# A change to a kernel

A Trainium2 kernel in raw Bass. Each change is traced through the code before it is run; then its result is given, and at the end why.

## The inputs

From the reference program:

~~~python
kernel_name = 'mk_adj_preln_d4_adj_r2_cc2d4e'
~~~

The reference program's inputs, by name, type and shape:

~~~text
x: float32 [8, 1024, 128]
adj: float32 [8, 1024, 1024]
L0_gnn_eps: float32 [1]
L0_gnn_W1: float32 [128, 256]
L0_gnn_b1: float32 [256]
L0_gnn_W2: float32 [256, 128]
L0_gnn_b2: float32 [128]
L1_gnn_W: float32 [128, 128]
L1_gnn_b: float32 [128]
L2_gnn_W_q: float32 [128, 128]
L2_gnn_W_k: float32 [128, 128]
L2_gnn_W_v: float32 [128, 128]
L2_gnn_W_e: float32 [8, 1]
L2_gnn_W_o: float32 [128, 128]
L3_gnn_W: float32 [4, 128, 128]
L3_gnn_w1: float32 [4, 128]
L3_gnn_b1: float32 [4]
L3_gnn_w2: float32 [4, 128]
L3_gnn_b2: float32 [4]
L3_gnn_alpha: float32 [4]
L3_gnn_bias: float32 [4, 128]
~~~

## The kernel

This version passes the check below. Parts that the changes do not touch are left out, as marked.

~~~python
from contextlib import ExitStack
import numpy as np
import concourse.bass as bass
from concourse import mybir
F32 = mybir.dt.float32
BF16 = mybir.dt.bfloat16
I32 = mybir.dt.int32
ALU = mybir.AluOpType
ACT = mybir.ActivationFunctionType
AX = mybir.AxisListType
P = 128
MASKED = -1.0e30
PENALTY = 1.0e9
LN_EPS = 1e-5
TINY = 1e-20
LEAK = 0.2
def graph_layers(nc, x_in, adj, eps0, W1, b1, W2, b2, Wg, bg, Wq, Wk, Wv, We, Wo,
                 W3, w31, b31, w32, b32, alpha, bias3, out, scratch, shifts):
    NB, N, D = x_in.shape
    T = N // P
    C1 = W1.shape[1] // P
    H = We.shape[0]
    HD = D // H
    H3 = W3.shape[0]
    HALF = 512
    NH = N // HALF
    PARTS = 3
    KS = 6 * HD
    RING = 8
    SCALE = float(HD) ** -0.5
    assert D == P and C1 * P == W1.shape[1] and NH == 2 and (T * H + T + T * H3) % RING == 0 and H == 8 and T == 8
    HT = T // 2
    TILES = T * H + T + T * H3
    uses, count = {}, [0] * 4
    def use(unit, *key):
        uses[key] = (unit, count[unit])
        count[unit] += 1
# ... lines 38 to 51 left out
    DIRECT = 2
    MAX_ORDER = [0, 2, 3, 4, 1, 5, 6, 7]
    for h in range(H):
        for i, t in enumerate(MAX_ORDER):
            use((h * T + i + 2) % 4, "max", h, t)
        if h == 5:
            use(2, "maxT", 0)
    use(3, "maxT", 1)
    FOLDS = 6
# ... lines 61 to 90 left out
    for t in range(T):
        use(2 + t % 2, "tail", t)
    with ExitStack() as ctx:
        def sb(name, shape, dt=F32):
            return ctx.enter_context(nc.sbuf_tensor(name, shape, dt))
        def sem(name):
            return ctx.enter_context(nc.semaphore(name))
        U = [ctx.enter_context(nc.psum_tensor(f"U{i}", [P, N], F32)) for i in range(4)]
        ident = sb("ident", [P, P])
        identB = sb("identB", [P, P], BF16)
        identE = sb("identE", [P, P])
        w1 = sb("w1", [P, C1 * P])
        w2 = sb("w2", [P, C1, P])
        b1c = sb("b1c", [P, C1])
        b2r = sb("b2r", [P, P])
        bgr = sb("bgr", [P, P])
        wT = sb("wT", [P, 5, P])
        w3 = sb("w3", [P, H3, P])
        b3r = sb("b3r", [P, H3, P])
        u12 = sb("u12", [P, 2, H3])
        col = sb("col", [P, 64])
        epsc, wec, b31c, b32c, alc = col[:, 0:1], col[:, 1:1 + H], col[:, 10:10 + H3], col[:, 14:14 + H3], col[:, 18:18 + H3]
        oneE, one, wabs, wpos, oma, mhalf = col[:, 22:23], col[:, 23:24], col[:, 24:24 + H], col[:, 32:32 + H], col[:, 40:40 + H3], col[:, 48:48 + T]
        wneg = col[:, 56:56 + H]
        signf = sb("signf", [P, H])
        signi = sb("signi", [P, H], I32)
        adjN = sb("adjN", [P, T, N])
        adjB = adjN[:, :, :].rearrange("p t n -> p (t n)").bitcast(BF16).rearrange("p (t n) -> p t n", t=T)
        mask0 = sb("mask0", [P, N], BF16)
        maskN = [mask0[:, :]] + [adjB[:, t - 1, 0:N] for t in range(1, T)]
        adjT = sb("adjT", [P, T, N])
        pm = sb("pm", [P, 2 * 2 * N])
        hb = pm[:, :].rearrange("p (t c) -> p t c", t=T)
        m0 = sb("m0", [P, N])
        stacks = sb("stacks", [P, 2 * H * N], BF16)
        qs = stacks[:, 0:H * N].rearrange("p (h n) -> p h n", h=H)
        ks = stacks[:, H * N:].rearrange("p (h n) -> p h n", h=H)
        s32 = stacks[:, :].bitcast(F32)
        vals = s32[:, 0:T * H3 * P].rearrange("p (t h d) -> p t h d", t=T, h=H3)
        numT = s32[:, T * H3 * P:].rearrange("p (h n) -> p h n", h=H3)
        ring = sb("ring", [P, RING, N])
        hid = ring[:, 0:C1, :]
        flat = ring[:, :, :].rearrange("p k n -> p (k n)")
        folds = flat.bitcast(BF16).rearrange("p (s k n) -> p s k n", s=2, k=RING)
        wnat = flat[:, 0:5 * P].rearrange("p (k d) -> p k d", k=5)
        w3v = flat[:, N:2 * N].rearrange("p (k h d) -> p k h d", k=2, h=H3)
        utmp = flat[:, 2 * N:2 * N + H3 * P].rearrange("p (h d) -> p h d", h=H3)
        misc = sb("misc", [P, 3 * N])
        parts = misc[:, :].bitcast(BF16).rearrange("p (s k n) -> p s k n", s=2, k=PARTS)
        rho = misc[:, 0:2 * N].rearrange("p (h n) -> p h n", h=2)
        tail = misc[:, :].rearrange("p (k c) -> p k c", c=HALF)
        va = sb("va", [P, T, H, 32])
        denS = va[:, :, :, :].rearrange("p t h c -> p (t h c)").rearrange("p (h n) -> p h n", h=H3)
        xin = sb("xin", [P, T, P])
# ... lines 145 to 148 left out
        caT = sb("caT", [P, N])
        drep = m0[:, :].rearrange("p (t h c) -> p t h c", t=T, h=H3)
        st = sb("st", [P, T, 6])
        mv = sb("mv", [P, T, 2])
# ... lines 153 to 174 left out
        plain_sum = sem("plain_sum")
        mask_ready = sem("mask_ready")
        x_loaded = sem("x_loaded")
        x_taken = sem("x_taken")
        x_based = sem("x_based")
        x_stored = sem("x_stored")
        x_final = sem("x_final")
        full = [sem(f"full{i}") for i in range(4)]
        free = [sem(f"free{i}") for i in range(4)]
        own_stats = sem("own_stats")
        own_main = sem("own_main")
        own_tail = sem("own_tail")
        elu_part = sem("elu_part")
        passed = sem("passed")
        relu_neg = sem("relu_neg")
        mneg_ready = sem("mneg_ready")
        ln_var = sem("ln_var")
        ln_rstd = sem("ln_rstd")
        ln_coef = sem("ln_coef")
        h_ready = sem("h_ready")
        deg_ok = sem("deg_ok")
        parts_own = sem("parts_own")
        parts_ready = sem("parts_ready")
        parts_out = sem("parts_out")
        stacked0 = [sem(f"stacked0_{h}") for h in range(H)]
        stacked = sem("stacked")
        folded = sem("folded")
        shift_out = sem("shift_out")
        shift_in = [sem(f"shift_in{c}") for c in range(2)]
        ones_row = sem("ones_row")
        m0_ready = sem("m0_ready")
        pm_ready = sem("pm_ready")
        pm_used = sem("pm_used")
        mixed = sem("mixed")
        drep_ready = sem("drep_ready")
        weights = sem("weights")
        tile_used = sem("tile_used")
        f2_part = sem("f2_part")
        f2_max = sem("f2_max")
        f2_mid = sem("f2_mid")
        tjdj = sem("tjdj")
        amrep_ready = sem("amrep_ready")
        d_ready = sem("d_ready")
        k_ready = sem("k_ready")
        hb_ready = sem("hb_ready")
        elu_ready = sem("elu_ready")
        elu_sum = sem("elu_sum")
        N_W = 20
        OWN_STATS, OWN_MAIN, OWN_TAIL = 4 + T + 4, 37, 2 * T
        block = ctx.enter_context(nc.Block())
        def wait_full(eng, b, *key):
            u, n = uses[key]
            eng.wait_ge(full[u], b * count[u] + n + 1)
            return U[u]
        def wait_free(b, *key):
            u, n = uses[key]
            nc.tensor.wait_ge(free[u], b * count[u] + n + 1)
            return U[u]
        def wait_read(eng, b, *key):
            u, n = uses[key]
            eng.wait_ge(free[u], b * count[u] + n + 2)
        def wait_fold(eng, b, h, step):
            eng.wait_ge(folded, b * FOLDS * H + fold_order.index((h, step)) + 1)
        def apart(eng):
            eng.sem_inc(passed, 1)
        def freed(ins, *key):
            return ins.then_inc(free[uses[key][0]], 1)
        def filled(ins, *key):
            return ins.then_inc(full[uses[key][0]], 1)
# ... lines 244 to 246 left out
        def row(ap):
            return ap.partition_broadcast(P)
        def graphs(eng, prologue, main, between, epilogue):
            prologue()
            with eng.Fori(0, NB - 1) as b:
                main(b, True)
                between(b)
            main(NB - 1, False)
            epilogue(NB - 1)
        BETWEEN = [("agg", 0), ("tail", 0), ("agg", 1), ("agg", 2), ("tail", 1), ("agg", 3), ("tail", 2), ("agg", 4), ("agg", 5),
# ... lines 257 to 259 left out
        def _(sp):
            n = 0
            def load(dst, src):
                nonlocal n
                n += 1
                sp.dma_start(dst, src).then_inc(w_in, 16)
            def load_adj(b):
                for t in range(T):
                    sp.dma_start(adjN[:, t, :], adj_v[bass.ds(b, 1), t].rearrange("a p m -> (a p) m")).then_inc(adj_in[t], 16)
            def load_x(b):
                sp.dma_start(xin[:, :, :], x_v[bass.ds(b, 1)].rearrange("a p t d -> (a p) t d")).then_inc(x_loaded, 16)
            load_x(0)
            load_adj(0)
            load(w1[:, :], W1)
            load(w2[:, :, :], W2.rearrange("(c p) n -> p c n", p=P))
            for c in range(C1):
                load(b1c[:, c:c + 1], b1[c * P:(c + 1) * P].unsqueeze(1))
            load(b2r[:, :], row(b2))
            load(bgr[:, :], row(bg))
            for i, w in enumerate((Wg, Wq, Wk, Wv, Wo)):
                load(wnat[:, i, :], w)
            load(w3[:, :, :], W3.rearrange("h f o -> f h o"))
            load(b3r[:, :, :].rearrange("p h o -> p (h o)"), row(bias3.rearrange("h o -> (h o)")))
            load(w3v[:, 0, :, :].rearrange("p h o -> p (h o)"), row(w31.rearrange("h o -> (h o)")))
            load(w3v[:, 1, :, :].rearrange("p h o -> p (h o)"), row(w32.rearrange("h o -> (h o)")))
            load(epsc, row(eps0))
            load(wec, row(We.rearrange("h o -> (h o)")))
            load(b31c, row(b31))
            load(b32c, row(b32))
            load(alc, row(alpha))
            assert n == N_W
            def main(b, more):
                wait_read(sp, b, "q")
                apart(sp)
                wait_read(sp, b, "k")
                for h in range(H):
                    for s, dst in enumerate((qs, ks)):
                        sp.dma_start(dst[0:HD, h, :], parts[h * HD:(h + 1) * HD, s, 0, :]).then_inc(stacked0[h], 16)
                for s in range(2):
                    sp.wait_ge(parts_ready, b * 2 + s + 1)
                    sp.dma_start(scratch[s].rearrange("k r n -> r k n"), parts[:, s, :, :]).then_inc(parts_out, 16)
                sp.wait_ge(parts_out, b * 32 + 32)
                for s, dst in ((0, qs), (1, ks)):
                    src = scratch[s].rearrange("k (h d) n -> k d h n", h=H)
                    order = (0, 0, 0, 1, 1, 2) if s == 0 else (0, 1, 2, 0, 1, 0)
                    for i, k in enumerate(order):
                        if i:
                            sp.dma_start(dst[i * HD:(i + 1) * HD, :, :], src[k]).then_inc(stacked, 16)
                for c in range(2):
                    wait_read(sp, b, "maxT", c)
                    sp.dma_start(shifts[c * 4 * N:(c + 1) * 4 * N].rearrange("(k p) -> k p", p=P), mrow[:, c, :]).then_inc(shift_out, 16)
                    sp.wait_ge(shift_out, b * 32 + 16 * c + 16)
                    sp.dma_start(qs[KS:KS + 1, 4 * c:4 * c + 4, :].rearrange("a h n -> a (h n)"),
                                 shifts[c * 4 * N:(c + 1) * 4 * N].unsqueeze(0)).then_inc(shift_in[c], 16)
                if more:
                    for t in MAX_ORDER[-4:]:
                        wait_read(sp, b, "max", H - 1, t)
                        apart(sp)
                    load_adj(b + 1)
                    sp.wait_ge(x_taken, b + 1)
                    apart(sp)
                    load_x(b + 1)
            def store(b):
                sp.wait_ge(x_final, b * T + T)
                apart(sp)
                sp.dma_start(out_v[bass.ds(b, 1)].rearrange("a p t d -> (a p) t d"), hb[:, :, 0:P]).then_inc(x_stored, 16)
            graphs(sp, lambda: None, main, store, store)
            sp.wait_ge(x_stored, NB * 16)
        @block.gpsimd
        def _(pool):
            nc.gpsimd.memset(ident[:, :], 0.0).then_inc(setup_pool, 1)
            nc.gpsimd.memset(one, 1.0).then_inc(setup_pool, 1)
            nc.gpsimd.memset(mhalf, -0.5).then_inc(setup_pool, 1)
            pool.wait_ge(setup_pool, 3)
            nc.gpsimd.affine_select(out=ident[:, :], in_=ident[:, :], compare_op=ALU.not_equal, fill=1.0,
                                    base=0, pattern=[[-1, P]], channel_multiplier=1).then_inc(setup_pool, 1)
            pool.wait_ge(setup_pool, 4)
            pool.wait_ge(w_in, 16 * N_W)
            def norm(b, k):
                for half in range(2):
                    c = slice(half * HT, half * HT + HT)
                    pool.wait_ge(ln_var, b * 8 + 2 * k + half + 1)
                    nc.gpsimd.tensor_tensor(rstd[:, c], ve[:, c], mhalf[:, c], ALU.pow).then_inc(ln_rstd, 1)
            def stats(b):
                norm(b, 0)
                pool.wait_ge(deg_ok, b * 2 + 1)
                nc.gpsimd.tensor_tensor(dpos, degc, mhalf, ALU.pow).then_inc(deg_ok, 1)
                pool.wait_ge(h_ready, b * 4 * T + T)
                nc.gpsimd.tensor_tensor(xin[:, :, :], xin[:, :, :], b2r[:, :].unsqueeze(1).to_broadcast([P, T, P]), ALU.add).then_inc(x_based, 1)
            def main(b, more):
                norm(b, 1)
                norm(b, 2)
                for s, (name, src) in enumerate((("q", tmpT), ("k", m0))):
                    wait_read(pool, b, name)
                    nc.gpsimd.tensor_tensor(src[:, :], src[:, :], parts[:, s, 0, :], ALU.subtract).then_inc(parts_own, 1)
                    pool.wait_ge(parts_own, b * 4 + 2 * s + 1)
                    apart(pool)
                    nc.gpsimd.tensor_copy(parts[:, s, 1, :], src[:, :]).then_inc(parts_own, 1)
                    pool.wait_ge(parts_own, b * 4 + 2 * s + 2)
                    nc.gpsimd.tensor_tensor(parts[:, s, 2, :], src[:, :], parts[:, s, 1, :], ALU.subtract).then_inc(parts_ready, 1)
                pool.wait_ge(parts_ready, b * 2 + 2)
                apart(pool)
                nc.gpsimd.memset(ks[KS:KS + 1, :, :], 1.0).then_inc(ones_row, 1)
                pool.wait_ge(ones_row, b + 1)
                for j in range(T):
                    if j:
                        pool.wait_ge(pm_ready, b * T + j)
                    else:
                        pool.wait_ge(parts_ready, b * 2 + 2)
                    apart(pool)
                    nc.gpsimd.tensor_scalar(m0[:, :], adjT[:, j, :], 0.0, MASKED, ALU.is_equal, ALU.mult).then_inc(m0_ready, 1)
                    pool.wait_ge(m0_ready, b * T + j + 1)
                    if j >= 2:
                        pool.wait_ge(pm_used, b * T + j - 1)
                    s = (j % 2) * 2 * N
                    nc.gpsimd.tensor_tensor(pm[:, s:s + N], m0[:, :], adjT[:, j, :], ALU.add)
                    nc.gpsimd.tensor_tensor(pm[:, s + N:s + 2 * N], m0[:, :], adjT[:, j, :], ALU.subtract).then_inc(pm_ready, 1)
                norm(b, 3)
                pool.wait_ge(f2_part, b + 1)
                apart(pool)
                nc.gpsimd.partition_all_reduce(f2x, f2p, P, bass.bass_isa.ReduceOp.max).then_inc(f2_max, 1)
                pool.wait_ge(h_ready, b * 4 * T + 4 * T)
                pool.wait_ge(pm_used, b * T + T)
                for t in range(T):
                    nc.gpsimd.tensor_tensor(hb[:, t, :].rearrange("p (h d) -> p h d", h=H3), b3r[:, :, :],
                                            hN[:, t, :].unsqueeze(1).to_broadcast([P, H3, P]), ALU.add).then_inc(hb_ready, 1)
                if more:
                    stats(b + 1)
            def elu_sums(b, t):
                o = 3 * (t % 2)
                pool.wait_ge(elu_ready, b * T + t + 1)
                nc.gpsimd.tensor_tensor(tail[:, o, :], tail[:, o + 1, :], tail[:, o + 2, :], ALU.add).then_inc(elu_part, 1)
                pool.wait_ge(elu_part, b * 2 * T + 2 * t + 1)
                nc.gpsimd.tensor_tensor(tail[:, o, 0:2 * P], tail[:, o, 0:2 * P], tail[:, o, 2 * P:4 * P], ALU.add).then_inc(elu_part, 1)
                pool.wait_ge(elu_part, b * 2 * T + 2 * t + 2)
                nc.gpsimd.tensor_tensor(tail[:, o, 0:P], tail[:, o, 0:P], tail[:, o, P:2 * P], ALU.add).then_inc(elu_sum, 1)
            def between(b):
                for t in range(T):
                    elu_sums(b, t)
                pool.wait_ge(x_stored, b * 16 + 16)
            graphs(pool, lambda: stats(0), main, between, lambda b: [elu_sums(b, t) for t in range(T)])
        @block.scalar
        def _(act):
            act.wait_ge(w_in, 16 * N_W)
            act.wait_ge(setup_pe, 1)
            nc.scalar.activation(wT[:, :, :].rearrange("p k o -> p (k o)"), U[0][:, 0:5 * P], ACT.Copy).then_inc(setup_pe, 1)
            def normalise(b, k, src):
                for t in range(T):
                    if t % HT == 0:
                        act.wait_ge(ln_coef, b * 8 + 2 * k + t // HT + 1)
                    nc.scalar.activation(hN[:, t, :], src[:, t, :], ACT.Relu, bias=nm[:, t:t + 1],
                                         scale=rstd[:, t:t + 1]).then_inc(h_ready, 1)
            def sums(b, t):
                act.wait_ge(adj_max, b * T + t + 1)
                nc.scalar.activation(tmpT[:, :], adjN[:, t, :], ACT.Copy, accum_out=asum[:, t:t + 1]).then_inc(plain_sum, 1)
                act.wait_ge(plain_sum, b * T + t + 1)
                nc.scalar.activation(tmpT[:, :], adjN[:, t, :], ACT.Exp, bias=namax[:, t:t + 1],
                                     accum_out=esum[:, t:t + 1]).then_inc(adj_sum, 1)
                act.wait_ge(adj_sum, b * T + t + 1)
            def adj_turned(b, m, before=None):
                if before is not None:
                    act.wait_ge(mixed, before * T * H3 + (H3 - 1) * T + m + 1)
                to_sbuf(b, adjT[:, m, :], "adjT", m)
            def to_sbuf(b, dst, *key):
                u = wait_full(act, b, *key)
                freed(nc.scalar.activation(dst, u[:, :], ACT.Copy), *key)
            def hidden(b):
                for c in range(C1):
                    u = wait_full(act, b, "hid", c)
                    freed(nc.scalar.activation(hid[:, c, :], u[:, :], ACT.Relu, bias=b1c[:, c:c + 1]), "hid", c)
            def exp_rho(b, h):
                u = wait_full(act, b, "f1", h)
                if h >= 2:
                    act.wait_ge(mixed, b * T * H3 + (h - 1) * T)
                freed(nc.scalar.activation(rho[:, h % 2, :], u[:, :], ACT.Exp, bias=cb[:, h:h + 1],
                                           scale=-(1.0 - LEAK)), "f1", h)
            def shift_row(b, c):
                u = wait_full(act, b, "maxT", c)
                freed(nc.scalar.activation(mrow[:, c, :], u[0:4 * T, 0:P], ACT.Copy), "maxT", c)
# ... lines 439 to 500 left out
            def elus(b, t):
                o = 3 * (t % 2)
                wait_read(act, b, "tail", t)
                if t >= 2:
                    act.wait_ge(elu_sum, b * T + t - 1)
                nc.scalar.activation(tail[:, o + 1, :], tail[:, o, :], ACT.Relu, scale=-1.0).then_inc(relu_neg, 1)
                act.wait_ge(relu_neg, b * T + t + 1)
                nc.scalar.activation(tail[:, o + 1, :], tail[:, o + 1, :], ACT.Exp, scale=-1.0)
                nc.scalar.activation(tail[:, o + 2, :], tail[:, o, :], ACT.Relu).then_inc(elu_ready, 1)
            def between(b):
                for what, t in BETWEEN:
                    if what == "tail":
                        elus(b, t)
                    elif what == "agg out":
                        to_sbuf(b + 1, tmpT[:, :], "agg", 0)
                    elif what == "hid":
                        hidden(b + 1)
            def prologue():
                for t in range(T):
                    sums(0, t)
                normalise(0, 0, xin)
                for t in range(T):
                    adj_turned(0, t)
                to_sbuf(0, tmpT[:, :], "agg", 0)
                hidden(0)
            graphs(act, prologue, main, between, lambda b: [elus(b, t) for t in range(T)])
        @block.tensor
        def _(pe):
# ... lines 529 to 537 left out
            w3_all = w3[:, :, :].rearrange("p h o -> p (h o)")
            def half(ap, i):
                return ap[:, i * HALF:(i + 1) * HALF]
            def halves(u, lhsT, rhs):
                for i in range(NH):
                    last = pe.matmul(half(u, i), lhsT, half(rhs, i), start=True, stop=True)
                return last
            def aggregate(b, i, m, diag):
                u = wait_free(b, "agg", i) if m == 0 else U[uses["agg", i][0]]
                pe.wait_ge(h_ready, b * 4 * T + i * T + m + 1)
                for k in range(NH):
                    pe.matmul(half(u, k), hN[:, m, :], half(adjT[:, m, :], k), start=(m == 0), stop=False, skip_group_check=True)
                last = pe.matmul(u[:, m * P:(m + 1) * P], hN[:, m, :], diag, start=False, stop=(m == T - 1), skip_group_check=True)
                if m == T - 1:
                    filled(last, "agg", i)
            def node_rows(b, lhs, weights_T, *key):
                for k in range(2):
                    u = wait_free(b, *key, k)
                    for t in range(HT):
                        n = k * HT + t
                        last = pe.matmul(u[:, t * P:(t + 1) * P], lhs[:, n * P:(n + 1) * P], weights_T, start=True, stop=True)
                    filled(last, *key, k)
            def features_up(b, k, *key):
                u = wait_free(b, *key)
                for t in range(T):
                    pe.wait_ge(h_ready, b * 4 * T + k * T + t + 1)
                    last = pe.transpose(u[:, t * P:(t + 1) * P], hN[:, t, :], ident[:, :])
                filled(last, *key)
            def made(b, *key):
                wait_read(pe, b, *key)
            def turn_adj(b, m):
                u = wait_free(b, "adjT", m)
                for t in range(T):
                    if m == 0:
                        pe.wait_ge(adj_in[t], b * 16 + 16)
                    last = pe.transpose(u[:, t * P:(t + 1) * P], adjN[:, t, m * P:(m + 1) * P], ident[:, :])
                filled(last, "adjT", m)
            def aggregate_0(b, m):
                aggregate(b, 0, m, identE[:, :])
            def hidden(b):
                made(b, "agg", 0)
                for c in range(C1):
                    u = wait_free(b, "hid", c)
                    filled(halves(u, w1[:, c * P:(c + 1) * P], tmpT), "hid", c)
            def mlp_out(b):
                for c in range(C1):
                    made(b, "hid", c)
                for k in range(2):
                    u = wait_free(b, "mlp", k)
                    for t in range(HT):
                        n = k * HT + t
                        for c in range(C1):
                            last = pe.matmul(u[:, t * P:(t + 1) * P], hid[:, c, n * P:(n + 1) * P], w2[:, c, :], start=(c == 0), stop=(c == C1 - 1))
                    filled(last, "mlp", k)
            def attend(b, j, g, k):
                pv = U[uses["pv", g][0]]
                if k == 0:
                    pe.wait_ge(weights, b * (T * H + T) + j * H + 4 * g + 4)
                for h4 in range(4):
                    h = 4 * g + h4
                    last = pe.matmul(pv[32 * h4:32 * h4 + 32, k * HALF:(k + 1) * HALF], va[:, j, h, :],
                                     half(ring[:, (j * H + h) % RING, :], k),
                                     start=(j == 0), stop=(j == T - 1), tile_position=(0, 32 * h4), skip_group_check=True)
                if k == 1:
                    last.then_inc(tile_used, 4)
            def sum_columns(b, h, j):
                d = wait_free(b, "den", h) if j == 1 else U[uses["den", h][0]]
                n = T * H + T + h * T + j
                for par in range(2):
                    for k in range(NH):
                        c = 32 * (par * NH + k)
                        last = pe.matmul(d[c:c + 32, 0:HALF], drep[:, j - 1 + par, h, :], half(ring[:, (n - 1 + par) % RING, :], k),
                                         start=(j == 1), stop=(j == T - 1), tile_position=(0, c), skip_group_check=True)
                last.then_inc(tile_used, 2)
            def turn_sums(b, h):
                u = wait_free(b, "denT", h)
                made(b, "den", h)
                for c in range(HALF // P):
                    last = pe.matmul(u[:, c * 4:c * 4 + 4], denS[:, h, c * P:(c + 1) * P], ident[:, 0:P:32], start=True, stop=True)
                filled(last, "denT", h)
            def f1_rows(b, h):
                u = wait_free(b, "f1", h)
                filled(halves(u, u12[:, 0, h:h + 1].to_broadcast([P, P]), hT), "f1", h)
            def main(b, more):
                for m in range(T):
                    aggregate(b, 1, m, ident[:, :])
                made(b, "agg", 1)
                node_rows(b, tmpT, wT[:, 0, :], "lin1")
                features_up(b, 2, "hT", 2)
                made(b, "hT", 2)
                u = wait_free(b, "q")
                filled(halves(u, wT[:, 1, :], hT), "q")
                u = wait_free(b, "k")
                filled(halves(u, wT[:, 2, :], hT), "k")
                u = wait_free(b, "v")
                for t in range(T):
                    last = pe.matmul(u[:, t * P:(t + 1) * P], hT[:, t * P:(t + 1) * P], wT[:, 3, :], start=True, stop=True)
                filled(last, "v")
                for h in range(H):
                    pe.wait_ge(stacked0[h], b * 32 + 32)
                    for t in MAX_ORDER:
                        u = wait_free(b, "max", h, t)
                        for i in range(NH):
                            last = pe.matmul(half(u, i), qs[0:HD, h, t * P:(t + 1) * P], half(ks[0:HD, h, :], i), start=True, stop=t < DIRECT)
                        if t >= DIRECT:
                            if h == 0:
                                pe.wait_ge(mask_ready, b * T + t + 1)
                            for i in range(NH):
                                last = pe.matmul(half(u, i), identB[:, :], half(maskN[t], i), start=False, stop=True)
                        filled(last, "max", h, t)
                    if h == 5:
                        turn_shifts(b, 0)
                turn_shifts(b, 1)
                pe.wait_ge(stacked, b * 160 + 160)
                pe.wait_ge(ones_row, b + 1)
                made(b, "v")
                for g in range(2):
                    wait_free(b, "pv", g)
                for j in range(T):
                    for g in range(2):
                        if j == 0:
                            pe.wait_ge(shift_in[g], b * 16 + 16)
                        before = (j, 0) if g else (j - 1, 1)
                        for h4 in range(4):
                            h = 4 * g + h4
                            u = wait_free(b, "score", j, h)
                            filled(halves(u, ks[0:KS + 1, h, j * P:(j + 1) * P], qs[0:KS + 1, h, :]), "score", j, h)
                            if before[0] >= 0 and h4 >= 2:
                                attend(b, *before, h4 - 2)
                attend(b, T - 1, 1, 0)
                attend(b, T - 1, 1, 1)
                pe.wait_ge(tile_used, b * TILES + T * H)
                pe.sem_inc(full[uses["pv", 0][0]], 1)
                pe.sem_inc(full[uses["pv", 1][0]], 1)
                for g, src in ((0, tmpT), (1, hT)):
                    u = wait_free(b, "oN", g)
                    made(b, "pv", g)
                    for t in range(T):
                        last = pe.transpose(u[:, t * P:(t + 1) * P], src[:, t * P:(t + 1) * P], ident[:, :])
                    filled(last, "oN", g)
                u = wait_free(b, "oT")
                made(b, "oN", 0)
                made(b, "oN", 1)
                for t in range(T):
                    last = pe.transpose(u[:, t * P:(t + 1) * P], hN[:, t, :], ident[:, :])
                filled(last, "oT")
                made(b, "oT")
                node_rows(b, hT, wT[:, 4, :], "wo")
                features_up(b, 3, "hT", 3)
                made(b, "hT", 3)
                u = wait_free(b, "f2")
                for t in range(T):
                    last = pe.matmul(u[:, t * H3:(t + 1) * H3], hT[:, t * P:(t + 1) * P], u12[:, 1, :], start=True, stop=True)
                filled(last, "f2")
                u = wait_free(b, "amax")
                pe.wait_ge(amrep_ready, b + 1)
                for t in range(T):
                    last = pe.transpose(u[:, t * P:(t + 1) * P], m0[:, t * P:(t + 1) * P], ident[:, :])
                filled(last, "amax")
                f1_rows(b, 0)
                f1_rows(b, 1)
                def softmax_adj(j):
                    u = wait_free(b, "ca") if j == 0 else U[uses[("ca",)][0]]
                    n = T * H + j
                    pe.wait_ge(weights, b * (T * H + T) + n + 1)
                    for k in range(NH):
                        last = pe.matmul(half(u, k), hN[:, j, :], half(ring[:, n % RING, :], k), start=(j == 0), stop=(j == T - 1),
                                         skip_group_check=True)
                    last.then_inc(tile_used, 1)
                for t in range(T):
                    u = wait_free(b, "fts", t)
                    filled(pe.matmul(u[:, 0:H3 * P], hT[:, t * P:(t + 1) * P], w3_all, start=True, stop=True), "fts", t)
                    if t:
                        softmax_adj(t - 1)
# ... lines 712 to 714 left out
                pe.wait_ge(drep_ready, b + 1)
                made(b, "fts", T - 2)
                made(b, "fts", T - 1)
                for h in range(H3):
                    u = wait_free(b, "num", h)
                    for j in range(T):
                        pe.wait_ge(mixed, b * T * H3 + h * T + j + 1)
                        for k in range(NH):
                            last = pe.matmul(half(u, k), vals[:, j, h, :], half(ring[:, (T * H + T + h * T + j) % RING, :], k),
                                             start=(j == 0), stop=(j == T - 1), skip_group_check=True)
                        if j == T - 1:
                            filled(last, "num", h)
# ... lines 727 to 739 left out
            def turn_shifts(b, c):
                u = wait_free(b, "maxT", c)
                pe.wait_ge(mneg_ready, b * 2 + c + 1)
                apart(pe)
                filled(pe.transpose(u[0:4 * T, 0:P], mneg[:, 4 * c:4 * c + 4, :].rearrange("p h t -> p (h t)"), ident[:, :]), "maxT", c)
            def finish_rows(b, t):
                u = wait_free(b, "tail", t)
                if t == 0:
                    made(b, "ca")
                    for h in range(H3):
                        made(b, "num", h)
                for h in range(H3):
                    pe.transpose(u[:, h * P:(h + 1) * P], numT[:, h, t * P:(t + 1) * P], ident[:, :])
                filled(pe.matmul(u[:, HALF:2 * HALF], caT[:, t * P:(t + 1) * P], w3_all, start=True, stop=True), "tail", t)
            def between(b):
                for what, t in BETWEEN:
                    if what == "tail":
                        finish_rows(b, t)
                    elif what == "agg":
                        aggregate_0(b + 1, t)
                    elif what == "hid":
                        hidden(b + 1)
                    elif what == "mlp":
                        mlp_out(b + 1)
            def prologue():
                for t in range(T):
                    turn_adj(0, t)
                for m in range(T):
                    aggregate_0(0, m)
                hidden(0)
                mlp_out(0)
            graphs(pe, prologue, main, between, lambda b: [finish_rows(b, t) for t in range(T)])
        @block.vector
        def _(dve):
            V = nc.vector
            k = [0]
            def setup(ins):
                k[0] += 1
                ins.then_inc(own_main, 1)
                dve.wait_ge(own_main, k[0])
            dve.wait_ge(w_in, 16 * N_W)
            dve.wait_ge(setup_pool, 4)
            setup(V.tensor_scalar(oneE, epsc, 1.0, None, ALU.add))
            setup(V.tensor_copy(identB[:, :], ident[:, :]))
            setup(V.tensor_scalar(identE[:, :], ident[:, :], oneE, None, ALU.mult))
            setup(V.tensor_scalar(wneg, wec, -1.0, None, ALU.mult))
            setup(V.tensor_tensor(wabs, wec, wneg, ALU.max))
            setup(V.tensor_scalar(wabs, wabs, TINY, None, ALU.max))
            setup(V.tensor_scalar(wpos, wec, 0.0, None, ALU.max))
            setup(V.tensor_scalar(signf[:, :], wec, 0.0, float(N), ALU.is_lt, ALU.mult))
            setup(V.tensor_copy(signi[:, :], signf[:, :]))
            setup(V.tensor_scalar(oma, alc, -1.0, 1.0, ALU.mult, ALU.add))
            for i in range(2):
                setup(V.tensor_tensor(utmp[:, :, :], w3[:, :, :], w3v[:, i, :, :], ALU.mult))
                setup(V.tensor_reduce(u12[:, i, :], utmp[:, :, :], AX.X, ALU.add))
            dve.sem_inc(setup_dve, 3)
            SET = k[0]
            sign = [dve.value_load(signi[0:1, h:h + 1], min_val=0, max_val=N) for h in range(H)]
            chains = {"stats": (own_stats, OWN_STATS, 0),
                      "main": (own_main, OWN_MAIN, SET), "tail": (own_tail, OWN_TAIL, 0)}
            steps = {}
            def begin(b, phase):
                steps[phase] = [b, 0]
            def own(phase, ins):
                s, per_graph, base = chains[phase]
                steps[phase][1] += 1
                b, c = steps[phase]
                ins.then_inc(s, 1)
                s_at = b * per_graph + base + c
                dve.wait_ge(s, s_at)
            def end(phase):
                assert steps[phase][1] == chains[phase][1], (phase, steps[phase][1])
            def own_freed(b, ins, *key):
                freed(ins, *key)
                wait_read(dve, b, *key)
            def layer_norm(b, i, src, phase, ready=None, with_degree=False):
                for k in range(2):
                    if ready:
                        ready(k)
                    for t in range(k * HT, k * HT + HT):
                        last = V.bn_stats(st[:, t, :], src[:, t, :])
                    own(phase, last)
                    apart(dve)
                    for t in range(k * HT, k * HT + HT):
                        last = V.bn_aggr(mv[:, t, :], st[:, t, :])
                    own(phase, last)
                    c = slice(k * HT, k * HT + HT)
                    V.tensor_scalar(ve[:, c], mv[:, c, 1], LN_EPS, None, ALU.add).then_inc(ln_var, 1)
                for k in range(2):
                    c = slice(k * HT, k * HT + HT)
                    dve.wait_ge(ln_rstd, b * 8 + 2 * i + k + 1)
                    if with_degree:
                        own(phase, V.tensor_tensor(rstd[:, c], rstd[:, c], dinv[:, c], ALU.mult))
                    V.scalar_tensor_tensor(nm[:, c], mv[:, c, 0], -1.0, rstd[:, c], ALU.mult, ALU.mult).then_inc(ln_coef, 1)
            def half_nodes(u):
                return u[:, 0:HALF].rearrange("p (t d) -> p t d", t=HT)
            def adj_max_tile(b, t):
                dve.wait_ge(adj_in[t], b * 16 + 16)
                own("stats", V.tensor_reduce(amax[:, t:t + 1], adjN[:, t, :], AX.X, ALU.max))
                V.tensor_scalar(namax[:, t:t + 1], amax[:, t:t + 1], -1.0, None, ALU.mult).then_inc(adj_max, 1)
            def first_norm(b):
                dve.wait_ge(x_loaded, b * 16 + 16)
                layer_norm(b, 0, xin, "stats")
            def degrees(b):
                dve.wait_ge(adj_sum, b * T + T)
                own("stats", V.tensor_scalar(deg, asum, 1.0, None, ALU.add))
                V.tensor_scalar(degc, deg, 1e-30, None, ALU.max).then_inc(deg_ok, 1)
                dve.wait_ge(deg_ok, b * 2 + 2)
                own("stats", V.tensor_scalar(deg, deg, 0.0, None, ALU.is_gt))
                own("stats", V.tensor_tensor(dinv, deg, dpos, ALU.mult))
                own("stats", V.reciprocal(re, esum))
                end("stats")
            def masks(b):
                wait_full(dve, b, "adjT", T - 1)
                for t in range(T):
                    if t:
                        dve.wait_ge(mask_ready, b * T + t)
                    V.tensor_scalar(maskN[t], adjN[:, t, :], 0.0, MASKED, ALU.is_equal, ALU.mult).then_inc(mask_ready, 1)
            def layer_0(b):
                dve.wait_ge(x_based, b + 1)
                for k in range(2):
                    u = wait_full(dve, b, "mlp", k)
                    c = slice(k * HT, (k + 1) * HT)
                    freed(V.tensor_tensor(x[:, c, :], xin[:, c, :], half_nodes(u), ALU.add), "mlp", k)
            def main(b, more):
                begin(b, "main")
                layer_norm(b, 1, x, "main", ready=lambda k: wait_read(dve, b, "mlp", k), with_degree=True)
                dve.sem_inc(x_taken, 1)
                for k in range(2):
                    c = slice(k * HT, (k + 1) * HT)
                    u = wait_full(dve, b, "lin1", k)
                    ins = V.tensor_tensor(hN[:, c, :], half_nodes(u), dinv[:, c].unsqueeze(2).to_broadcast([P, HT, P]), ALU.mult)
                    own_freed(b, ins, "lin1", k)
                    own("main", V.tensor_tensor(hN[:, c, :], hN[:, c, :], bgr[:, :].unsqueeze(1).to_broadcast([P, HT, P]), ALU.add))
                    own("main", V.scalar_tensor_tensor(x[:, c, :], hN[:, c, :], 0.0, x[:, c, :], ALU.max, ALU.add))
                layer_norm(b, 2, x, "main")
                u = wait_full(dve, b, "k")
                V.tensor_copy(parts[:, 1, 0, :], u[:, :])
                freed(V.tensor_copy(m0[:, :], u[:, :]), "k")
                def fold(h, step):
                    width = HALF >> max(step - 1, 0)
                    if step < 2:
                        wait_read(dve, b, "max", h, DIRECT + 3 * step + 2)
                        f = folds[:, h % 2, 3 * step:3 * step + 3, :]
                    else:
                        wait_fold(dve, b, h, step - 1)
                        f = folds[:, h % 2, 0:T - DIRECT, :]
                    if step == FOLDS - 1:
                        ins = V.tensor_reduce(mx[:, h, DIRECT:T], f[:, :, 0:2 * width], AX.X, ALU.max)
                    else:
                        ins = V.tensor_tensor(f[:, :, 0:width], f[:, :, 0:width], f[:, :, width:2 * width], ALU.max)
                    ins.then_inc(folded, 1)
                def direct_max(h, t):
                    u = wait_full(dve, b, "max", h, t)
                    apart(dve)
                    freed(V.tensor_tensor_reduce(u[:, :], u[:, :], maskN[t], 1.0, 3.0 * MASKED, ALU.add, ALU.max,
                                                 mx[:, h, t:t + 1]), "max", h, t)
                def shifts_of(c):
                    wait_fold(dve, b, 4 * c + 3, FOLDS - 1)
                    wait_read(dve, b, "max", 4 * c + 3, DIRECT - 1)
                    g = slice(4 * c, 4 * c + 4)
                    own("main", V.tensor_tensor(mneg[:, g, :], wpos[:, g].unsqueeze(2).to_broadcast([P, 4, T]),
                                                amax.unsqueeze(1).to_broadcast([P, 4, T]), ALU.mult))
                    own("main", V.tensor_tensor(mneg[:, g, :], mneg[:, g, :], mx[:, g, :], ALU.add))
                    V.tensor_scalar(mneg[:, g, :], mneg[:, g, :], -1.0, None, ALU.mult).then_inc(mneg_ready, 1)
                for h in range(H):
                    direct_max(h, 0)
# ... lines 907 to 921 left out
                for j in range(T):
                    dve.wait_ge(pm_ready, b * T + j + 1)
                    for h in range(H):
# ... lines 925 to 928 left out
                        ins = V.scalar_tensor_tensor(ring[:, n % RING, :], pm[:, bass.ds(sign[h] + (j % 2) * 2 * N, N)],
                                                     wabs[:, h:h + 1], u[:, :], ALU.mult, ALU.add)
                        freed(ins, "score", j, h)
                    wait_read(dve, b, "score", j, H - 2)
                    wait_read(dve, b, "score", j, H - 1)
                    dve.sem_inc(pm_used, 1)
                dve.wait_ge(pm_ready, b * T + T)
                V.tensor_copy(m0[:, :].rearrange("p (t d) -> p t d", t=T), amax.unsqueeze(2).to_broadcast([P, T, P])).then_inc(amrep_ready, 1)
                own("main", V.tensor_tensor(r2[:, :, :], oma.unsqueeze(2).to_broadcast([P, H3, T]), re.unsqueeze(1).to_broadcast([P, H3, T]), ALU.mult))
                for g in range(2):
                    u = wait_full(dve, b, "oN", g)
                    o4 = u[:, :].rearrange("p (t h d) -> p t h d", t=T, h=4)
                    own("main", V.reciprocal(rden[:, :, :], o4[:, :, :, HD]))
                    for hh in range(4):
                        ins = V.tensor_tensor(hN[:, :, (g * 4 + hh) * HD:(g * 4 + hh + 1) * HD], o4[:, :, hh, 0:HD],
                                              rden[:, :, hh].unsqueeze(2).to_broadcast([P, T, HD]), ALU.mult)
                    own_freed(b, ins, "oN", g)
                def add_wo(k):
                    u = wait_full(dve, b, "wo", k)
                    c = slice(k * HT, (k + 1) * HT)
                    own_freed(b, V.tensor_tensor(x[:, c, :], x[:, c, :], half_nodes(u), ALU.add), "wo", k)
                layer_norm(b, 3, x, "main", ready=add_wo)
                u = wait_full(dve, b, "f2")
                own_freed(b, V.tensor_tensor(f2[:, :, :], u[:, 0:T * H3].rearrange("p (t h) -> p t h", t=T),
                                             b32c.unsqueeze(1).to_broadcast([P, T, H3]), ALU.add), "f2")
                V.tensor_reduce(f2p, f2[:, :, :].rearrange("p t h -> p h t"), AX.X, ALU.max).then_inc(f2_part, 1)
                dve.wait_ge(f2_max, b + 1)
                own("main", V.tensor_tensor(cb, b31c, f2x, ALU.add))
# ... lines 957 to 973 left out
                for h in range(H3):
                    wait_read(dve, b, "f1", h)
                    own("main", V.tensor_scalar(rho[:, h % 2, :], rho[:, h % 2, :], 1.0, None, ALU.min))
                    for j in range(T):
# ... lines 978 to 981 left out
                        V.scalar_tensor_tensor(ring[:, n % RING, :], rho[:, h % 2, :], tj[:, j, h:h + 1], adjT[:, j, :],
                                               ALU.max, ALU.mult).then_inc(mixed, 1)
                        if more and h < 2 and j % 2 == 0:
                            adj_max_tile(b + 1, h * HT + j // 2)
# ... lines 986 to 995 left out
            def columns(b, h):
                u = wait_full(dve, b, "denT", h)
                d4 = u[:, 0:16].rearrange("p (c g) -> p c g", g=4)
                for k in range(NH):
                    last = V.tensor_copy(den[:, h, k * 4:k * 4 + 4], d4[:, :, k])
                own("main", last)
                for k in range(NH):
                    last = V.tensor_tensor(den[:, h, k * 4:k * 4 + 4], den[:, h, k * 4:k * 4 + 4], d4[:, :, NH + k], ALU.add)
                own_freed(b, last, "denT", h)
# ... lines 1005 to 1018 left out
            def finish(b, t):
                o = 3 * (t % 2)
                dve.wait_ge(elu_sum, b * T + t + 1)
                own("tail", V.tensor_scalar(tail[:, o, 0:P], tail[:, o, 0:P], 1.0 / H3, -1.0, ALU.mult, ALU.add))
                V.tensor_tensor(hb[:, t, 0:P], x[:, t, :], tail[:, o, 0:P], ALU.add).then_inc(x_final, 1)
                dve.wait_ge(x_final, b * T + t + 1)
            def between(b):
                begin(b, "tail")
                masks(b + 1)
                for what, t in BETWEEN:
                    if what == "tail":
                        combine(b, t)
                finish(b, T - 2)
                finish(b, T - 1)
                end("tail")
                layer_0(b + 1)
            def prologue():
                begin(0, "stats")
                for t in range(T):
                    adj_max_tile(0, t)
                first_norm(0)
                degrees(0)
                masks(0)
                layer_0(0)
            def epilogue(b):
                begin(b, "tail")
                for t in range(T):
                    combine(b, t)
                finish(b, T - 2)
                finish(b, T - 1)
                end("tail")
            graphs(dve, prologue, main, between, epilogue)
_INS = ['x', 'adj', 'L0_gnn_eps', 'L0_gnn_W1', 'L0_gnn_b1', 'L0_gnn_W2', 'L0_gnn_b2', 'L1_gnn_W', 'L1_gnn_b',
        'L2_gnn_W_q', 'L2_gnn_W_k', 'L2_gnn_W_v', 'L2_gnn_W_e', 'L2_gnn_W_o', 'L3_gnn_W', 'L3_gnn_w1', 'L3_gnn_b1',
        'L3_gnn_w2', 'L3_gnn_b2', 'L3_gnn_alpha', 'L3_gnn_bias']
def kernel(**inputs):
# ... lines 1055 to 1060 left out
    for name in _INS:
        a = _np.ascontiguousarray(inputs[name])
        arrays[f"in_{name}"] = a
        args.append(nc.dram_tensor(f"in_{name}", a.shape, _mybir.dt.from_np(a.dtype), kind="ExternalInput").ap())
    shape = inputs['x'].shape
    out = nc.dram_tensor("out_x", shape, _mybir.dt.float32, kind="ExternalOutput").ap()
    scratch = nc.dram_tensor("scratch_qk_parts", (2, 3, shape[2], shape[1]), _mybir.dt.bfloat16, kind="Internal").ap()
    shifts = nc.dram_tensor("scratch_shifts", (inputs['L2_gnn_W_e'].shape[0] * shape[1],), _mybir.dt.bfloat16, kind="Internal").ap()
# ... lines 1069 to 1072 left out
~~~

## The check

Each version is built for the chip and then run in the instruction-level simulator with its race detector on. The run must end, and the outputs must be finite and agree with the reference within bounds. A version can fail by a data race, a semaphore race, a deadlock, NaN or inf, wrong values, a read of memory that it has not written, or a refusal by the build. The simulator fills memory that was never written with NaN and refuses most reads of bytes that still belong to an earlier tile.

## Change 1, to the kernel above

~~~diff
--- before.py
+++ after.py
@@ -112,11 +112,13 @@
         epsc, wec, b31c, b32c, alc = col[:, 0:1], col[:, 1:1 + H], col[:, 10:10 + H3], col[:, 14:14 + H3], col[:, 18:18 + H3]
         oneE, one, wabs, wpos, oma, mhalf = col[:, 22:23], col[:, 23:24], col[:, 24:24 + H], col[:, 32:32 + H], col[:, 40:40 + H3], col[:, 48:48 + T]
         wneg = col[:, 56:56 + H]
+        headm = sb("headm", [P, H])
         signf = sb("signf", [P, H])
         signi = sb("signi", [P, H], I32)
         adjN = sb("adjN", [P, T, N])
         adjB = adjN[:, :, :].rearrange("p t n -> p (t n)").bitcast(BF16).rearrange("p (t n) -> p t n", t=T)
         mask0 = sb("mask0", [P, N], BF16)
+        kh = [adjB[:, h, N:2 * N] for h in range(H)]
         maskN = [mask0[:, :]] + [adjB[:, t - 1, 0:N] for t in range(1, T)]
         adjT = sb("adjT", [P, T, N])
         pm = sb("pm", [P, 2 * 2 * N])
@@ -196,7 +198,7 @@
         parts_own = sem("parts_own")
         parts_ready = sem("parts_ready")
         parts_out = sem("parts_out")
-        stacked0 = [sem(f"stacked0_{h}") for h in range(H)]
+        k_head = sem("k_head")
         stacked = sem("stacked")
         folded = sem("folded")
         shift_out = sem("shift_out")
@@ -289,12 +291,6 @@
             load(alc, row(alpha))
             assert n == N_W
             def main(b, more):
-                wait_read(sp, b, "q")
-                apart(sp)
-                wait_read(sp, b, "k")
-                for h in range(H):
-                    for s, dst in enumerate((qs, ks)):
-                        sp.dma_start(dst[0:HD, h, :], parts[h * HD:(h + 1) * HD, s, 0, :]).then_inc(stacked0[h], 16)
                 for s in range(2):
                     sp.wait_ge(parts_ready, b * 2 + s + 1)
                     sp.dma_start(scratch[s].rearrange("k r n -> r k n"), parts[:, s, :, :]).then_inc(parts_out, 16)
@@ -303,8 +299,7 @@
                     src = scratch[s].rearrange("k (h d) n -> k d h n", h=H)
                     order = (0, 0, 0, 1, 1, 2) if s == 0 else (0, 1, 2, 0, 1, 0)
                     for i, k in enumerate(order):
-                        if i:
-                            sp.dma_start(dst[i * HD:(i + 1) * HD, :, :], src[k]).then_inc(stacked, 16)
+                        sp.dma_start(dst[i * HD:(i + 1) * HD, :, :], src[k]).then_inc(stacked, 16)
                 for c in range(2):
                     wait_read(sp, b, "maxT", c)
                     sp.dma_start(shifts[c * 4 * N:(c + 1) * 4 * N].rearrange("(k p) -> k p", p=P), mrow[:, c, :]).then_inc(shift_out, 16)
@@ -633,12 +628,13 @@
                 for t in range(T):
                     last = pe.matmul(u[:, t * P:(t + 1) * P], hT[:, t * P:(t + 1) * P], wT[:, 3, :], start=True, stop=True)
                 filled(last, "v")
+                made(b, "q")
                 for h in range(H):
-                    pe.wait_ge(stacked0[h], b * 32 + 32)
+                    pe.wait_ge(k_head, b * H + h + 1)
                     for t in MAX_ORDER:
                         u = wait_free(b, "max", h, t)
                         for i in range(NH):
-                            last = pe.matmul(half(u, i), qs[0:HD, h, t * P:(t + 1) * P], half(ks[0:HD, h, :], i), start=True, stop=t < DIRECT)
+                            last = pe.matmul(half(u, i), parts[:, 0, 0, t * P:(t + 1) * P], half(kh[h], i), start=True, stop=t < DIRECT)
                         if t >= DIRECT:
                             if h == 0:
                                 pe.wait_ge(mask_ready, b * T + t + 1)
@@ -648,7 +644,7 @@
                     if h == 5:
                         turn_shifts(b, 0)
                 turn_shifts(b, 1)
-                pe.wait_ge(stacked, b * 160 + 160)
+                pe.wait_ge(stacked, b * 192 + 192)
                 pe.wait_ge(ones_row, b + 1)
                 made(b, "v")
                 for g in range(2):
@@ -781,6 +777,7 @@
             dve.wait_ge(setup_pool, 4)
             setup(V.tensor_scalar(oneE, epsc, 1.0, None, ALU.add))
             setup(V.tensor_copy(identB[:, :], ident[:, :]))
+            setup(V.tensor_reduce(headm[:, :], ident[:, :].rearrange("p (h d) -> p h d", h=H), AX.X, ALU.add))
             setup(V.tensor_scalar(identE[:, :], ident[:, :], oneE, None, ALU.mult))
             setup(V.tensor_scalar(wneg, wec, -1.0, None, ALU.mult))
             setup(V.tensor_tensor(wabs, wec, wneg, ALU.max))
@@ -875,7 +872,9 @@
                 layer_norm(b, 2, x, "main")
                 u = wait_full(dve, b, "k")
                 V.tensor_copy(parts[:, 1, 0, :], u[:, :])
-                freed(V.tensor_copy(m0[:, :], u[:, :]), "k")
+                own_freed(b, V.tensor_copy(m0[:, :], u[:, :]), "k")
+                for h in range(H):
+                    V.tensor_scalar(kh[h], parts[:, 1, 0, :], headm[:, h:h + 1], None, ALU.mult).then_inc(k_head, 1)
                 def fold(h, step):
                     width = HALF >> max(step - 1, 0)
                     if step < 2:
~~~

### Trace

1. Hunks in order.
- Allocation: new SBUF tensor `headm` `[P, H]` fp32. New views `kh[h] = adjB[:, h, N:2 * N]`, the upper 2N bytes of each 4N-byte row of `adjN[:, h, :]`, as bf16.
- Semaphores: eight `stacked0` go, one `k_head` comes.
- SP `main`: the waits on "q" and "k" and sixteen DMAs from `parts` into `qs`/`ks` rows 0:HD go.
- SP stacking: `if i:` goes, so i = 0 also loads rows 0:HD from `scratch`; `stacked` now gets 12 DMAs.
- PE: `made(b, "q")` added; wait on `k_head`; the max matmul takes `parts[:, 0, 0, ...]` and `kh[h]` over 128 partitions.
- PE: `stacked` threshold 160 becomes 192 per graph.
- DVE setup: `headm` is reduced from `ident`.
- DVE `main`: the "k" copy becomes `own_freed`, then eight `tensor_scalar` writes of `kh[h]`, each incrementing `k_head`.

2. Bytes of `kh`. With N = 1024 a row `adjN[:, t, :]` is 4096 bytes. `maskN[t]` for t = 1..7 is `adjB[:, t - 1, 0:N]`, bytes 0..2047 of rows 0..6. `kh[h]` is bytes 2048..4095 of rows 0..7. No overlap, so masks read later by `direct_max` and by the `identB` matmul survive. `mask0` is separate memory.

3. Is `adjN` dead when `kh` is written? Its readers are `adj_max_tile` (DVE), `sums` (ACT), `turn_adj` (PE) and `masks` (DVE). `masks` starts with `wait_full(dve, b, "adjT", T - 1)`: the PE reads are over, since PE fills the tiles in order and matmuls complete in order. The ACT reads end before `dve.wait_ge(adj_sum, b * T + T)` in `degrees`; in the prologue this call precedes `masks(0)`. Its steady-state call is in left-out lines, but `masks` already overwrites the lower halves of rows 0..6 under the same need. The last mask reads all of row 7 with no wait of its own after it. DVE is strict FIFO by the Trainium skill's tensor-engine page, and in `main` `own("main", last)` waits on later DVE instructions before `kh[7]` is written. That closes it.

4. Next load over `kh`. `load_adj(b + 1)` follows `wait_read(sp, b, "max", H - 1, t)` for `MAX_ORDER[-4:]` = 1, 5, 6, 7, which covers the four units. Each such read follows a `full` increment on the PE matmul after all `kh[7]` reads, and PE reached h = 7 only with `k_head` at b*8+8. So both the writes of `kh` and their reads lie before the DMA.

5. Values of `headm`. `ident` viewed as `p h d` with H = 8, d = 16, reduced over X, gives shape `[P, 8]`: 1 where p // 16 == h, else 0. `dve.wait_ge(setup_pool, 4)` puts the finished `ident` first; `setup` waits for the result. `SET = k[0]` absorbs the extra increment in `own_main`. A fp32 `[P, 1]` scalar with bf16 input and output is legal on DVE. All operands are SBUF and start at partition 0.

6. Values of the max matmul. `parts[:, 0, 0, tP:(t+1)P]` holds q in bf16 with head h on partitions 16h..16h+15, as the removed line `parts[h * HD:(h + 1) * HD, s, 0, :]` confirms. `kh[h]` is bf16 k on those partitions and zero elsewhere. Contracting 128 rows gives the former 16-row product, plus exact zeros from finite q. Output is `[128, 512]` per bank, both operands bf16, and `start`/`stop` are unchanged. The `identB` matmul still accumulates onto it with the same column and partition coverage.

7. Who writes `parts[:, 0, 0, :]` before PE reads it? The evacuation of "q" is in left-out ACT lines. The old SP code read this block after `wait_read(sp, b, "q")`, and pool still reads it after `wait_read(pool, b, name)`. `made(b, "q")` is the same threshold, `b * count[u] + n + 2`, so PE gets the same guarantee.

8. Who writes `parts[:, 1, 0, :]` before `kh`? DVE's own `tensor_copy`, followed by the `m0` copy; `own_freed` then waits on "k"'s free count. FIFO completion puts the first copy before it, so the same-engine read-after-write, which the Trainium skill says the DRAIN does not make safe, has a semaphore.

9. `k_head` counts. Graph 0: DVE increments 1..8, PE waits h+1 = 1..8. Graph 1: 9..16 against 8+h+1. Only DVE increments, in order. Can graph 1's increments run ahead into graph 0's waits? DVE waits for "max" reads and later tiles before graph 1, which need PE past all of graph 0's. No ambiguity.

10. Deadlock question. DVE's `kh` block needs only "k" full, which PE issued before "v". PE's `made(b, "q")` needs ACT's evacuation of "q", which the removed SP path also needed before `stacked0` could rise. DVE does not wait for max before writing `kh`. No cycle on these edges.

11. `stacked`: two streams of six, 12 * 16 = 192, and PE waits the full total, so no partial count passes. Row 0 of both `order` tuples is part 0, so rows 0:16 receive the same bf16 q or k from `src[0]`, shaped `[16, H, N]`, as `dst[0:HD, :, :]`.

12. Removed waits. SP now first waits `parts_ready`, b*2+1. Pool reaches that increment only after `wait_read(pool, b, "q")`, likewise "k" for s = 1, so the `scratch` DMA sees all three parts. The DMAs into `qs`/`ks` start later than before; the old users of that memory (`vals`, `numT`) were already behind `store`, which waits `x_final`. `ks[KS]` from pool is row 96, outside rows 0:96.

13. Is `parts` overwritten while newly read? It aliases `rho` and `tail`. `exp_rho` waits for "f1" full, issued by PE after every max matmul and hence after all `kh` writes had read `parts[:, 1, 0, :]`. Pool's writes go to slots 1 and 2 only. `tail` comes later still. Closed.

14. Space: `headm` adds 32 bytes per partition; `kh` adds none.

15. Weighing. No printed access was found unordered and no count disagrees. The riskiest new access is the `kh` write into live-looking `adjN` rows; it is closed by the `adjT` wait in `masks` on one side and by the last-four "max" waits before `load_adj` on the other. The residual doubt is a left-out user of those upper halves. The forecast is a pass.

Verdict before the run: it passes the check (chance of passing: 89 in 100).

### Result

The version passed the check.

## Why change 1 passed

A near version failed with a data race:

~~~text
RaceCondition: Single-core race (core 0)
READ(misc) without proper synchronization with prior op WRITE(misc) which is Activation instruction #55, but this READ is only synchronized with Activation instructions through #54.
Prior Instruction I-796 : ACT Activation wait:S[full3]>=R[Activation_tmp_793] out=[dt.bfloat16@misc_set:[[6144, 128], [1, 1024]]] in=[dt.float32@U3_set:[[1024, 128], [1, 1024]], 0, 0.25, 0] func=ActivationFunctionType.Copy 
[cut]
~~~

From that version to this one:

~~~diff
--- before.py
+++ after.py
@@ -629,4 +629,5 @@
                     last = pe.matmul(u[:, t * P:(t + 1) * P], hT[:, t * P:(t + 1) * P], wT[:, 3, :], start=True, stop=True)
                 filled(last, "v")
+                made(b, "q")
                 for h in range(H):
                     pe.wait_ge(k_head, b * H + h + 1)
~~~

The easiest place to break is the first read of `parts[:, 0, 0, ...]` by PE. The change replaces `pe.wait_ge(stacked0[h], b * 32 + 32)` with a wait on `k_head`. The old wait carried the q ordering: SP waited `wait_read(sp, b, "q")` before the DMAs that raised `stacked0`. `k_head` is raised by DVE after its "k" copies and says nothing about ACT's copy of "q". The added `made(b, "q")` restores the edge: PE waits until `free` of q's unit reaches `b * count[u] + n + 2`, which needs ACT's increment when its copy completes.

The near version lacks that one line. Its message names ACT instruction #55, `I-796`, writing `dt.bfloat16@misc_set:[[6144, 128], [1, 1024]]` from `U3_set`. The row is 2 * 3 * 1024 = 6144 bf16 values, the run is 1024 long and no offset is printed, which fits `parts[:, 0, 0, :]`; ACT was ordered only through #54. The reader is cut from the message; it is likely the first max matmul, since the only differing line is a PE wait just before it.

The rule comes from the message and the code: a read must be ordered after another engine's write by a wait that covers that write. The skill's overview likewise says engines synchronise only through semaphores. The chip itself was not run.

The trace in hindsight. Step 7 decided it: it matched `made(b, "q")` to the removed wait at the threshold `n + 2`, though step 15 ranks the `kh` write as riskier. Step 4 is false in "Each such read follows a `full` increment on the PE matmul after all `kh[7]` reads": in `MAX_ORDER` the last four are 1, 5, 6, 7, and the fills for 1, 5 and 6 come before the `kh[7]` reads for 7. Only the fill for 7 follows them all; its wait is among the four, so the order still holds. Steps 3 and 7 rest partly on left-out lines (the steady-state `degrees` call, ACT's evacuation of "q"). The pass settles, for the simulator, step 15's doubt about another user of the upper halves.

To carry over. When a change removes a DMA staging step and lets an engine read the staged source directly, check that every producer the old wait covered transitively still has a wait on the new reader.
